# A change to a kernel

A Trainium2 kernel in raw Bass. Each change is traced through the code before it is run; then its result is given, and at the end why.

## The inputs

From the reference program:

~~~python
kernel_name = 'mk_decoder_postln_d1_seqx_r8_a140e9'
~~~

The reference program's inputs, by name, type and shape:

~~~text
x: float32 [32, 100, 128]
ctx_1024: float32 [32, 1444, 128]
L0_attn_W_r: float32 [128, 128]
L0_attn_b_r: float32 [128]
L0_attn_W_k: float32 [128, 128]
L0_attn_b_k: float32 [128]
L0_attn_W_v: float32 [128, 128]
L0_attn_b_v: float32 [128]
L0_attn_W_g: float32 [128, 128]
L0_attn_b_g: float32 [128]
L0_attn_W_o: float32 [128, 128]
L0_attn_b_o: float32 [128]
L0_attn_decay: float32 [16, 1, 1]
L0_attn_eta: float32 [16, 1, 1]
L0_attn_time_mix_r: float32 [1, 1, 128]
L0_attn_time_mix_k: float32 [1, 1, 128]
L0_attn_time_mix_v: float32 [1, 1, 128]
L0_attn_time_mix_g: float32 [1, 1, 128]
L0_attn_gn_weight: float32 [128]
L0_attn_gn_bias: float32 [128]
L0_xattn_Wq: float32 [128, 128]
L0_xattn_bq: float32 [128]
L0_xattn_Wk: float32 [128, 128]
L0_xattn_bk: float32 [128]
L0_xattn_Wv: float32 [128, 128]
L0_xattn_bv: float32 [128]
L0_xattn_Wo: float32 [128, 128]
L0_xattn_bo: float32 [128]
L0_ffn_gate_w: float32 [8, 128]
L0_ffn_gate_b: float32 [8]
L0_ffn_w1: float32 [8, 128, 128]
L0_ffn_b1: float32 [8, 128]
L0_ffn_w2: float32 [8, 128, 128]
L0_ffn_b2: float32 [8, 128]
L0_ffn_w3: float32 [8, 128, 128]
L0_ffn_b3: float32 [8, 128]
~~~

## The kernel

This version passes the check below. Parts that the changes do not touch are left out, as marked.

~~~python
from contextlib import ExitStack
import concourse.bass as bass
from concourse import mybir
F32 = mybir.dt.float32
BF16 = mybir.dt.bfloat16
I32 = mybir.dt.int32
U32 = mybir.dt.uint32
ALU = mybir.AluOpType
ACT = mybir.ActivationFunctionType
AX = mybir.AxisListType
RMAX = bass.bass_isa.ReduceOp.max
B, T, C = 32, 100, 128
H, D = 16, 8
S = 1444
# ... lines 15 to 17 left out
GT = G * T
Q4 = 4
NQ = H // Q4
# ... lines 21 to 27 stand in the diff
NU = KT * 2
SS = 3
NP = 6
MAXN = (D ** 0.5) * 2.0
SCORE_BOUND = 64.0
STEPS = 6
CW = 16
CHUNKS = tuple((t, min(CW, T - t)) for t in range(0, T, CW))
NCK = len(CHUNKS)
SPANS = ((0, 1), (1, 3), (3, NCK))
UNITS = tuple(u for lo, hi in SPANS for u in (*((w, c) for c in range(lo, hi) for w in (1, 2)),
                                              *((0, c) for c in range(lo, hi))))
FIRST = tuple(3 * lo for lo, _ in SPANS)
KV_UP_TO = tuple(3 * lo + 2 * (hi - lo) for lo, hi in SPANS)
ROWS = tuple((CW * lo, min(CW * hi, T)) for lo, hi in SPANS)
NSP = len(SPANS)
RING = 8
DEC_MIN = 0.75
NUN = len(UNITS)
GUNITS = tuple((3, c) for c in range(NCK))
XPARTS = ((0, 16), (16, 48), (48, 80), (80, T))
# ... lines 49 to 54 stand in the diff
def rows_of(t):
    return LAST if t == KT - 1 else 128
def build(nc, xT, ctxT, Wrkvg, mix, WoT, vec_c, bias_t, dec_in, eta_in,
          Wq, Wk, Wv, Wxo, gate_wT, gate_b, dec_all_in, headsel_in, mask_in, w1, w2, w3, b12, b3, ident_in, iota_in, out):
    with ExitStack() as ctx:
        def sb(name, shape, dt=F32):
            return ctx.enter_context(nc.sbuf_tensor(name, shape, dt))
        def sem(name):
            return ctx.enter_context(nc.semaphore(name))
        v_d = nc.dram_tensor("v_d", (B, 128, KT * H * VW), F32).ap()
        k_d = nc.dram_tensor("k_d", (B, C, S), F32).ap()
        ident = sb("ident", [128, 128])
        iota = sb("iota", [128, E])
        mix_s = sb("mix_s", [C, 4])
        mixc_s = sb("mixc_s", [C, 4])
        wo_s = sb("wo_s", [C, C])
        wog = sb("wog", [C, C])
        vecc = sb("vecc", [C, 9])
        bo2 = sb("bo2", [C, 1])
        bias_s = sb("bias_s", [T, 2, C])
        dec = sb("dec", [128, Q4])
        root_eta = sb("root_eta", [128, Q4])
        wq_s = sb("wq_s", [C, C])
        wk_s = sb("wk_s", [C, C])
        wv_s = sb("wv_s", [C, C])
        wxo_s = sb("wxo_s", [C, C])
# ... lines 81 to 87 stand in the diff
        flags = sb("flags", [1, 4], I32)
        headsel = sb("headsel", [C, H])
        headmask = sb("headmask", [C, Q4])
        qabs = sb("qabs", [C, B])
        kabs = sb("kabs", [C, 2])
        kbound = sb("kbound", [C, B])
        top_bound = sb("top_bound", [H, 1])
        xo = sb("xo", [128, B * C])
        arena = sb("arena", [128, ARENA])
        def view(off, n, dt=F32, rows=128):
            v = arena[0:rows, off:off + n]
            if dt != F32:
                v = v.bitcast(dt)
            return v
        at = [0]
        def carve(n):
            o = at[0]
            at[0] += n
            assert at[0] <= ARENA, at[0]
            return o
        def per_batch(v):
            return v.rearrange("p (b n) -> p b n", b=G)
        rkv = view(carve((T + 1) * 96), (T + 1) * 96).rearrange("p (t n) -> p t n", n=96)
        over_wkv = at[0]
        wkv = view(carve((T + 1) * 32), (T + 1) * 32).rearrange("p (t n) -> p t n", n=32)
        state = [view(carve(256), 256) for _ in range(2)]
# ... lines 114 to 119 left out
        ctx_s = [view(carve(S), S) for _ in range(2)]
        kbuf = [view(carve(S), S) for _ in range(2)]
        vbuf = [view(carve(KT * H * VW), KT * H * VW).rearrange("p (k h n) -> p k h n", k=KT, h=H) for _ in range(2)]
# ... lines 123 to 125 left out
        kT = [view(carve(S), S) for _ in range(2)]
        vst = [view(carve(KT * H * VW), KT * H * VW).rearrange("p (k n) -> p k n", k=KT) for _ in range(2)]
        qT = view(carve(B * T), B * T)
        qbd = [view(carve(Q4 * T), Q4 * T).rearrange("p (j t) -> p j t", j=Q4) for _ in range(2)]
        acc_s = view(carve(4 * T), 4 * T)
        rden = view(carve(H), H, rows=T)
# ... lines 132 to 137 stand in the diff
        w_prev = view(carve(4 * C), 4 * C).rearrange("p (w n) -> p w n", w=4)
        ev = [view(carve(CW * 32), CW * 32) for _ in range(NEV)]
        assert at[0] <= over_kT + 2 * S + 2 * KT * H * VW
        at[0] = over_kT + 2 * S + 2 * KT * H * VW
        ring = at[0]
        prod = [view(carve(320), 320).rearrange("p (h i j) -> p h i j", h=4, i=D) for _ in range(RING)]
# ... lines 144 to 148 left out
        prods = view(ring, RING * 320).rearrange("p (r n j) -> p r n j", r=RING, j=D + 2)
# ... lines 150 to 152 left out
        og = [view(carve(GT), GT) for _ in range(2)]
        x1T = [view(carve(GT), GT) for _ in range(2)]
        bst = view(carve(64), 64)
        bns1 = [view(carve(32), 32) for _ in range(2)]
        assert at[0] <= over_wkv
        at[0] = 0
        dif = [view(carve(UC), UC) for _ in range(2)]
# ... lines 160 to 170 left out
        x2T, h1, h2 = ([view(carve(GT), GT) for _ in range(2)] for _ in range(3))
        cwT = [view(carve(GT), GT, rows=E) for _ in range(2)]
        lg, top, topf, oh = (view(carve(G * E), G * E, rows=T).rearrange("p (b e) -> p b e", b=G) for _ in range(4))
        topi = view(carve(G * 8), G * 8, rows=T, dt=U32).rearrange("p (b e) -> p b e", b=G)
        sm3 = view(carve(128), 128, rows=T)
        ps = ctx.enter_context(nc.psum_tensor("ps", [128, 8, 512], F32))
# ... lines 177 to 180 left out
        xT_in = [sem(f"xT_in{i}") for i in range(4)]
        proj_done = sem("proj_done")
        evacuated = sem("evacuated")
        turned = sem("turned")
# ... lines 185 to 188 left out
        normed = sem("normed")
        early_in = sem("early_in")
        kk_done = sem("kk_done")
        gnb_posted = sem("gnb_posted")
        wog_ready = sem("wog_ready")
        chain = sem("chain")
# ... lines 195 to 208 stand in the diff
        clip_flag = sem("clip_flag")
        wkv_ready = sem("wkv_ready")
# ... lines 211 to 217 left out
        x1T_ready = sem("x1T_ready")
        q_posted = sem("q_posted")
# ... lines 220 to 226 stand in the diff
        scored = sem("scored")
        exp_done = sem("exp_done")
# ... lines 229 to 264 left out
        out_stored = [sem(f"out_stored{i}") for i in range(2)]
# ... lines 266 to 272 left out
        def passed(eng):
            eng.sem_inc(waits_passed, 1)
# ... lines 275 to 279 left out
                eng.wait_ge(sm, base + n[0])
            return link, n
# ... lines 282 to 290 stand in the diff
                sp.dma_start(xTt[:, 32 * (lo + 1):32 * (hi + 1)], xT[:, 32 * lo:32 * hi]).then_inc(xT_in[i], 16)
                if i == 0:
                    for dst, src in ((vecc, vec_c), (dec, dec_in), (root_eta, eta_in), (dec_all, dec_all_in)):
                        sp.dma_start(dst[:], src).then_inc(early_in, 16)
            for dst, src in ((ident, ident_in), (iota, iota_in), (wo_s, WoT), (bias_s, bias_t),
# ... lines 296 to 330 stand in the diff
            sp.dma_start(b12_s[:, :, :], b12).then_inc(experts_in, 16)
            sp.dma_start(b3_s[:, :], b3).then_inc(experts_in, 16)
            def next_k(b, u):
                sp.wait_ge(scored, NU * (b + 1))
                sp.wait_ge(kbound_ready, b + 1)
                passed(sp)
                load_k(b + 2, u)
            def next_v(b, u):
                sp.wait_ge(pv_done, NU * (b + 1))
                passed(sp)
                load_v(b + 2, u)
            with sp.Fori(0, B // 2 - 1) as i:
# ... lines 343 to 347 left out
            with sp.If(redo):
                sp.wait_ge(chore_taken, NCH * B)
                with sp.Fori(0, B) as b:
                    sp.wait_ge(g_taken, NCH * b + 1)
                    passed(sp)
                    sp.dma_start(kT[0][:, :], k_d[bass.ds(b, 1)].rearrange("o p n -> (o p) n")).then_inc(g_in, 16)
                    sp.dma_start(vst[0].rearrange("p k n -> p (k n)"),
                                 v_d[bass.ds(b, 1)].rearrange("o p n -> (o p) n")).then_inc(g_in, 16)
            with sp.Fori(0, NG // 2) as gg:
                for u in range(2):
                    g = gg * 2 + u
                    sp.wait_ge(out_ready, g + 1)
                    passed(sp)
                    sp.dma_start(out[bass.ds(g * G, G)].rearrange("b t n -> t b n"), fin[u][:, :, :]
                                 ).then_inc(out_stored[u], 16)
            for u in range(2):
# ... lines 364 to 407 stand in the diff
                nc.tensor.matmul(ps[:, u, 0:GT], wog[:], wkvT[:, g * GT:(g + 1) * GT], start=True, stop=True
                                 ).then_inc(o_posted, 1)
# ... lines 410 to 419 left out
            def q_projection(g, u):
# ... lines 421 to 423 left out
                for b in range(G):
                    last = nc.tensor.transpose(ps[:, 4 + u, b * T:(b + 1) * T], x1[:, g * G + b, :], ident[0:T, 0:T])
# ... lines 426 to 453 left out
            def scores(u, n):
                t, slot = n // 2, n % SS
                m = rows_of(t)
                for i in range(2):
                    lo = 32 * (2 * (n % 2) + i)
                    last = nc.tensor.matmul(ps[0:m, 2 * slot + i, 0:4 * T], kT[u][lo:lo + 32, t * 128:t * 128 + m],
                                            qbd[u][lo:lo + 32, :, :], start=True, stop=True)
                return last
            def pv_unit(u, n):
                m, un, t = rows_of(n // 2), n % 2, n // 2
                for j in range(4):
                    c = (8 * un + 2 * j) * VW
                    last = nc.tensor.matmul(ps[32 * j:32 * j + 2 * VW, 6, un * 200:un * 200 + 200],
                                            vst[u][0:m, t, c:c + 2 * VW],
                                            pexp[n % NP][0:m, j * 200:j * 200 + 200],
# ... lines 469 to 476 stand in the diff
                        pe.wait_ge(acc_copied, b)
                    if t == KT - 1:
                        passed(pe)
                    pv_unit(u, n).then_inc(pv_done, 1)
            def take_chore(b, name):
# ... lines 482 to 484 left out
                if not (isinstance(c, int) and c == 0):
                    pe.wait_ge(chore_taken, c)
# ... lines 487 to 493 stand in the diff
                        if not (first and n < SS):
                            pe.wait_ge(exp_done, NU * b + n - SS + 1)
                        if t == KT - 1:
                            passed(pe)
# ... lines 498 to 500 left out
                    elif not first:
                        pv_tile(b - 1, 1 - u, KT - 2 + t)
# ... lines 503 to 509 left out
            with nc.Fori(1, B // 2, engines=[pe.engine], hint_back_edge=True) as i:
                attention(2 * i, 0)
                attention(2 * i + 1, 1)
            for t in (KT - 2, KT - 1):
                pv_tile(B - 1, 1, t)
            pe.wait_ge(kbound_ready, B)
            nc.tensor.matmul(ps[0:H, 0, 0:B], headsel[:], kbound[:, :], start=True, stop=True).then_inc(bound_posted, 1)
            take_chore(B - 1, "sums")
            pe.wait_ge(bound_taken, 1)
            nc.tensor.transpose(ps[0:1, 0, 64:64 + H], top_bound[:, :], ident[0:H, 0:H]).then_inc(bound_posted, 1)
# ... lines 520 to 608 left out
            with pe.Fori(0, NG // 2 - 1) as gg:
                experts(gg * 2, 0, False)
                experts(gg * 2 + 1, 1, False)
            experts(NG - 2, 0, False)
# ... lines 613 to 623 stand in the diff
                if i >= NEV:
                    act.wait_ge(turned, i - NEV + 1)
                nc.scalar.activation(ev[i % NEV][:, 0:32 * n], src, ACT.Identity if w else ACT.Sigmoid,
                                     bias=vecc[:, 2 + w:3 + w]).then_inc(evacuated, 1)
            def square(k, after):
                lo, hi = ROWS[k]
                act.wait_ge(turned, KV_UP_TO[k])
                if k:
                    act.wait_ge(norm2_ready, k)
                    if after:
                        act.wait_ge(kk_done, k)
                nc.scalar.activation(sq[:, 0:64 * (hi - lo)].rearrange("p (t n) -> p t n", n=64),
                                     rkv[:, lo:hi, 32:96], ACT.Square).then_inc(kv_squared, 1)
            def root(k):
                lo, hi = ROWS[k]
                act.wait_ge(norm2_ready, k + 1)
                nc.scalar.activation(nrm[:, 8 * lo:8 * hi], nrm[:, 8 * lo:8 * hi], ACT.Sqrt).then_inc(norm_ready, 1)
# ... lines 641 to 644 left out
            def span(k, after=True):
                for i in range(FIRST[k], FIRST[k] + 3 * (SPANS[k][1] - SPANS[k][0])):
                    evacuate(i, *UNITS[i])
                square(k, after)
                if k == 0:
# ... lines 650 to 710 stand in the diff
            def x1T_copy(g, u):
                act.wait_ge(x1T_posted, g + 1)
                if g >= 2:
                    act.wait_ge(q_posted, g - 1)
                nc.scalar.activation(x1T[u][:, :], ps[:, 4 + u, 0:GT], ACT.Copy).then_inc(x1T_ready, 1)
            def x1_std(g):
                act.wait_ge(var_ready, g + 2)
                o = 32 * (g % 2)
                nc.scalar.activation(bst[0:T, o + 8:o + 12], bst[0:T, o:o + 8].rearrange("p (h n) -> p h n", n=2)[:, :, 1],
                                     ACT.Sqrt, bias=eps_s[0:T]).then_inc(std_ready, 1)
            def q_copy(g, u):
                act.wait_ge(q_posted, g + 1)
                nc.scalar.activation(qT[:, g * GT:(g + 1) * GT], ps[:, 6 + u, 0:GT], ACT.Identity, bias=vecc[:, 0:1]
# ... lines 724 to 732 left out
            def exps(b):
                first = isinstance(b, int) and b == 0
                for n in range(NU):
# ... lines 736 to 739 left out
                    nc.scalar.activation(pexp[n % NP][0:m, :].rearrange("p (a n) -> p a n", a=2),
                                         ps[0:m, 2 * (n % SS):2 * (n % SS) + 2, 0:4 * T], ACT.Exp,
                                         scale=float(D) ** -0.5).then_inc(exp_done, 1)
# ... lines 743 to 749 left out
            with act.If(redo):
                with act.Fori(0, B) as b:
                    for n in range(NU):
# ... lines 753 to 756 left out
                        nc.scalar.activation(pexp[n % NP][0:m, :], dif[n % 2][0:m, :], ACT.Exp,
                                             scale=float(D) ** -0.5).then_inc(g_exp, 1)
            def std(o):
                nc.scalar.activation(sm3[:, o + 40:o + 44],
                                     sm3[:, o + 32:o + 40].rearrange("p (h n) -> p h n", n=2)[:, :, 1],
                                     ACT.Sqrt, bias=eps_s[0:T]).then_inc(std3, 1)
# ... lines 763 to 765 left out
            def relus(g, u, first, last):
                for e in range(E + 1):
                    if e < E:
                        act.wait_ge(h1_posted, g * E + e + 1)
                        nc.scalar.activation(h1[e % 2][:, :], ps[:, 2 + e % 2, 0:GT], ACT.Relu,
                                             bias=b12_s[:, 0, e:e + 1]).then_inc(h1_ready, 1)
                    if e >= 1:
                        act.wait_ge(h2_posted, g * E + e)
                        act.wait_ge(h3_posted, g * E + e - 2 + 2)
                        nc.scalar.activation(h2[(e - 1) % 2][:, :], ps[:, 4 + (e - 1) % 2, 0:GT], ACT.Relu,
                                             bias=b12_s[:, 1, e - 1:e]).then_inc(h2_ready, 1)
# ... lines 777 to 788 left out
            with act.Fori(0, NG // 2 - 1) as gg:
                relus(gg * 2 + 1, 1, False, False)
                relus(gg * 2 + 2, 0, False, False)
            relus(NG - 1, 1, False, True)
            act.wait_ge(var3, 2 * NG)
# ... lines 794 to 800 stand in the diff
            may_clip = pool.value_load(flags[0:1, 0:1], min_val=0, max_val=1)
            with pool.If(may_clip):
                pool.sem_inc(rprod_ready, T)
            with pool.Else():
                def scale_r(m):
                    pool.wait_ge(turned, UNITS.index((0, 4 * m // CW)) + 1)
# ... lines 807 to 814 stand in the diff
                        pool.wait_ge(r_scaled, t // 4 + 1)
                    nc.gpsimd.tensor_tensor(
                        rprod.rearrange("p (h i j) -> p h i j", h=4, i=D),
# ... lines 818 to 823 stand in the diff
            redo = pool.value_load(flags[0:1, 1:2], min_val=0, max_val=1)
            with pool.If(redo):
                with pool.Fori(0, B) as b:
                    pool.wait_ge(g_rmax, b + 1)
                    passed(pool)
                    nc.gpsimd.partition_all_reduce(amax[:, :], rmax[:, :], 128, RMAX).then_inc(amax_ready, 1)
                    pool.wait_ge(amax_ready, b + 2)
                    passed(pool)
# ... lines 832 to 839 stand in the diff
            link, n = chained(dve, chain, 0)
            link(V.memset(xTt[:, 0:B], 0.0))
            link(V.memset(eps_s[:], 1e-5))
            link(V.memset(rkv[:, T:T + 1, :], 0.0))
# ... lines 844 to 847 left out
            link(V.tensor_scalar(mixc_s[:], mix_s[:], -1.0, 1.0, ALU.mult, ALU.add))
            V.tensor_tensor(w_now[:, :, :], wrkvg[:, :, :], mix_s[:].unsqueeze(2).broadcast_to([C, 4, C]),
                            ALU.mult).then_inc(mixed_w, 1)
            V.tensor_tensor(w_prev[:, :, :], wrkvg[:, :, :], mixc_s[:].unsqueeze(2).broadcast_to([C, 4, C]),
                            ALU.mult).then_inc(mixed_w, 1)
            def turn(i, w, c):
                t0, n = CHUNKS[c]
                dve.wait_ge(evacuated, i + 1)
                V.transpose(rkv[:, t0:t0 + n, 32 * w:32 * w + 32],
                            ev[i % NEV][:, 0:32 * n].rearrange("p (t n) -> p t n", n=32)).then_inc(turned, 1)
            def sum_squares(k):
                lo, hi = ROWS[k]
                dve.wait_ge(kv_squared, k + 1)
                V.tensor_reduce(nrm[:, 8 * lo:8 * hi], sq[:, 0:64 * (hi - lo)].rearrange("p (t d) -> p t d", d=D),
                                AX.X, ALU.add).then_inc(norm2_ready, 1)
            def norm(link, k):
                lo, hi = ROWS[k]
                n = hi - lo
                dve.wait_ge(norm_ready, k + 1)
                nv = nrm[:, 8 * lo:8 * hi]
                link(V.tensor_scalar_max(nv, nv, 1e-12))
                link(V.reciprocal(nv, nv))
                nv2 = nv.rearrange("p (t h) -> p t h", h=Q4)
                nv8 = nv.rearrange("p (t h) -> p t h", h=8)
                dve.wait_ge(sig_done, 3)
                link(V.tensor_tensor(nv2, nv2, root_eta[:].unsqueeze(1).broadcast_to([128, 2 * n, Q4]), ALU.mult))
                f = fk[:, 0:Q4 * n].rearrange("p (t h) -> p t h", h=Q4)
                link(V.tensor_tensor(f, nv8[:, :, 0:Q4], pw[:, lo:hi, :], ALU.mult))
                link(V.tensor_tensor(nv8[:, :, 0:Q4], nv8[:, :, 0:Q4], pwi[:, lo + 1:hi + 1, :], ALU.mult))
                dve.wait_ge(turned, KV_UP_TO[k])
                link(V.tensor_tensor(dk[:, lo:hi, :].rearrange("p t (h d) -> p t h d", d=D),
                                     rkv[:, lo:hi, 32:64].rearrange("p t (h d) -> p t h d", d=D),
                                     f.unsqueeze(3).broadcast_to([128, n, Q4, D]), ALU.mult))
                kv = rkv[:, lo:hi, 32:96].rearrange("p t (h d) -> p t h d", d=D)
                V.tensor_tensor(kv, kv, nv8.unsqueeze(3).broadcast_to([128, n, 8, D]), ALU.mult).then_inc(normed, 1)
            def neighbours(link, k):
                a, b = max(ROWS[k][0] - 1, 0), ROWS[k][1] - (k < NSP - 1)
                n = b - a
                dve.wait_ge(normed, k + 1)
                tmp = sq[:, 0:32 * n].rearrange("p (t n) -> p t n", n=32)
                link(V.tensor_tensor(tmp, rkv[:, a:b, 32:64], dk[:, a + 1:b + 1, :], ALU.mult))
                V.tensor_reduce(kk[:, a:b, :], tmp.rearrange("p t (h d) -> p t h d", d=D), AX.X, ALU.add
                                ).then_inc(kk_done, 1)
# ... lines 891 to 931 left out
            with dve.If(may_clip):
# ... lines 933 to 941 left out
                dve.sem_inc(chain, NSP)
                dve.wait_ge(normed, NSP)
                dve.wait_ge(turned, NUN)
                dve.sem_inc(recur, 1)
# ... lines 946 to 948 left out
                with dve.Fori(0, T) as t:
# ... lines 950 to 958 left out
                    dve.sem_inc(step_ss, 1)
# ... lines 960 to 962 left out
                    link(V.tensor_tensor(sth, sth, head(small[:, 0:4]), ALU.mult))
                    link(V.tensor_tensor(pr4, st4[0], over_i(vec_of(rkv, t, 0)), ALU.mult))
                    link(V.tensor_reduce(vec_of(wkv, t + 1, 0), pr4, AX.X, ALU.add))
                    assert n[0] == N_STEP, n
            with dve.Else():
# ... lines 968 to 970 left out
                def read_out(t):
                    dve.wait_ge(rprod_ready, t)
                    V.tensor_reduce(wkv[:, t, :].rearrange("p (h d) -> p h d", d=D),
                                    rprod.rearrange("p (h i j) -> p h i j", h=4, i=D), AX.X, ALU.add
                                    ).then_inc(recur, 1)
                def at(tile, t, o):
                    return tile[:, t, o:o + 32].rearrange("p (h d) -> p h d", d=D)
                def step(t):
                    u, p, base = t % 2, prod[t % RING], STEPS * t + 2 - (t > 0)
                    dve.wait_ge(recur, base - 1 - (t > 1))
                    V.tensor_tensor(p[:, :, :, 0:D], st4[u], over_i(at(dk, t + 1, 0)), ALU.mult).then_inc(recur, 1)
                    dve.wait_ge(recur, base - (t > 1))
                    V.tensor_tensor(up4, over_j(err), over_i(at(rkv, t, 32)), ALU.mult).then_inc(recur, 1)
                    V.scalar_tensor_tensor(p[:, :, :, D + 1], err, -1.0, kk[:, t, :].unsqueeze(2).broadcast_to(
# ... lines 985 to 991 stand in the diff
                        read_out(t)
                def turns(lo, hi):
                    for i in range(lo, hi):
                        turn(i, *UNITS[i])
                def kk_of(k):
                    neighbours(link, k)
                    dve.wait_ge(kk_done, k + 1)
                turns(0, 3)
                sum_squares(0)
                turns(3, 5)
                norm(link, 0)
                turns(5, 9)
                kk_of(0)
# ... lines 1005 to 1025 stand in the diff
            n_pre += NSP * (n_span + 1)
            dve.wait_ge(gnb_posted, 1)
            link, n = chained(dve, chain, n_pre)
            link(V.tensor_tensor(bo2[:], ps[:, 7, 0:1], vecc[:, 8:9], ALU.add))
            V.tensor_scalar(wog[:], wo_s[:], vecc[:, 6:7], None, ALU.mult).then_inc(wog_ready, 1)
# ... lines 1031 to 1042 left out
            for h in range(4):
                w = wkv[:, 1:T + 1, 8 * h:8 * h + 8]
                last = V.tensor_scalar(w, w, small[:, 64 + 2 * h:65 + 2 * h], small[:, 84 + h:85 + h],
                                       ALU.subtract, ALU.mult)
# ... lines 1047 to 1049 left out
            def gated(g, u):
# ... lines 1051 to 1053 left out
                V.scalar_tensor_tensor(og[u].rearrange("p (b t) -> p b t", b=G),
                                       ps[:, u, 0:GT].rearrange("p (b t) -> p b t", b=G), bo2[:],
                                       gT.rearrange("p (t b) -> p b t", b=B)[:, g * G:(g + 1) * G, :],
                                       ALU.add, ALU.mult).then_inc(og_ready, 1)
            def x1_stats(link, g, u):
# ... lines 1059 to 1061 left out
                    last = V.bn_stats(bns1[u][0:T, 6 * b:6 * b + 6], ps[0:T, 2 + u, b * C:(b + 1) * C])
                link(last)
                for b in range(G):
# ... lines 1065 to 1070 stand in the diff
                for b in range(G):
                    last = V.tensor_scalar(x1[:, g * G + b, :], ps[0:T, 2 + u, b * C:(b + 1) * C],
                                           bst[0:T, o + 2 * b:o + 2 * b + 1], bst[0:T, o + 12 + b:o + 13 + b],
                                           ALU.subtract, ALU.mult)
# ... lines 1075 to 1088 left out
            q_max(NG - 2)
            q_max(NG - 1)
# ... lines 1091 to 1097 stand in the diff
                V.tensor_tensor(kbound[:, bass.ds(b, 1)], kabs[:, u:u + 1], qabs[:, bass.ds(b, 1)], ALU.mult
                                ).then_inc(kbound_ready, 1)
            def spread_q(b, u):
                return V.tensor_tensor(qbd[u][:, :, :], qT[:, bass.ds(b * T, T)].unsqueeze(1).broadcast_to([C, Q4, T]),
                                       headmask[:].unsqueeze(2).broadcast_to([C, Q4, T]), ALU.mult)
            def take_sums(link):
                v = ps[0:T, 7, :].rearrange("p (h n) -> p h n", n=32)
                link(V.reciprocal(rden[:, :], v[:, :, D]))
                link(V.tensor_tensor(attn[:, :, :], v[:, :, 0:D], rden[:, :].unsqueeze(2).broadcast_to([T, H, D]),
                                     ALU.mult))
                return V.tensor_tensor(attn[:, :, :], attn[:, :, :],
                                       bias_s[:, 0, :].rearrange("p (h d) -> p h d", d=D), ALU.add)
            def take(b, name, link):
# ... lines 1111 to 1114 left out
                return V.tensor_tensor(x2in[:, bass.ds(b, 1), :].rearrange("p o n -> p (o n)"), ps[0:T, 7, 0:C],
                                       x1[:, bass.ds(b, 1), :].rearrange("p o n -> p (o n)"), ALU.add)
# ... lines 1117 to 1156 left out
            V.tensor_reduce(top_bound[:, :], ps[0:H, 0, 0:B], AX.X, ALU.max).then_inc(bound_taken, 1)
# ... lines 1158 to 1171 left out
            with dve.If(redo):
                with dve.Fori(0, B) as b:
                    spread_q(b, 0).then_inc(g_qbd, 1)
                    for n in range(NU):
                        un, m = n % 2, rows_of(n // 2)
                        dve.wait_ge(g_score1, NU * b + n + 1)
                        src = ps[0:m, 2 * (n % SS):2 * (n % SS) + 2, 0:4 * T]
                        dst = rmax[0:m, un * UC:(un + 1) * UC].rearrange("p (a n) -> p a n", a=2)
                        if n < 2:
                            V.tensor_copy(dst, src).then_inc(g_read, 1)
                        else:
                            dve.wait_ge(g_read, NU * b + n - 1)
                            V.tensor_tensor(dst, src, dst, ALU.max).then_inc(g_read, 1)
                    dve.wait_ge(g_read, NU * (b + 1))
                    dve.sem_inc(g_rmax, 1)
# ... lines 1187 to 1221 left out
            def prepare(link, g, u, part, done):
                def src(b):
# ... lines 1224 to 1226 left out
                elif part == 1:
                    normalise(link, src, x2[u], PRE, done).then_inc(x2_ready, 1)
# ... lines 1229 to 1271 left out
            def write_out(link, g, u, done):
                dve.wait_ge(out_stored[u], 8 * (g - u) + 16)
# ... lines 1274 to 1301 left out
            for freed in (h1_ready, h3_used, h3_posted):
                dve.sem_inc(freed, 2)
# ... lines 1304 to 1317 left out
def kernel(**inputs):
# ... lines 1319 to 1352 left out
    args = [nc.dram_tensor(n + "_dram", v.shape, mybir.dt.from_np(v.dtype), kind="ExternalInput").ap()
            for n, v in arrays.items()]
    args.append(nc.dram_tensor("out_dram", (B, T, C), F32, kind="ExternalOutput").ap())
# ... lines 1356 to 1358 left out
~~~

## The check

Each version is built for the chip and then run in the instruction-level simulator with its race detector on. The run must end, and the outputs must be finite and agree with the reference within bounds. A version can fail by a data race, a semaphore race, a deadlock, NaN or inf, wrong values, a read of memory that it has not written, or a refusal by the build. The simulator fills memory that was never written with NaN and refuses most reads of bytes that still belong to an earlier tile. The race detector takes semaphore waits and drains, with what follows from them, as order. Queue order serves between TensorE's matmuls and transposes, except in the row-tile case below; on another engine it does not order a compute instruction's write after an earlier compute instruction's read, whatever the distance. It also counts as data races, when nothing orders them, two engines on one PSUM bank and 32-partition quadrant, reads included; two matmuls from different row tiles of one tiling mode into one bank and quadrant; and two Pool instructions in which different Q7 cores both read or both write the same 16 partitions, the cores being counted from each operand's start partition. A wait on an engine's compute instruction covers its earlier compute instructions. Most reads of SBUF or PSUM bytes last written under another tensor's name are refused, padding included.

## Change 1, to the kernel above

~~~diff
--- before.py
+++ after.py
@@ -21,7 +21,7 @@
 KT = (S + 127) // 128
 LAST = S - (KT - 1) * 128
 VW = D + 1
-ARENA = 42080
+ARENA = 43524
 UC = 8 * T
 KC = (482, 482, 480)
 KV = 6
@@ -49,6 +49,32 @@
 XPART_OF = (0, 1, 1, 2, 2, 3, 3)
 NEV = 4
 NBK = 6
+EARLY = FIRST[2]
+NB3 = 3
+KEEP = 2
+ORDER = (*range(KEEP, B), *range(KEEP))
+def plan():
+    late, gate = list(range(EARLY, NUN)), list(range(NUN, NUN + NCK))
+    out = []
+    for p in range(B):
+        if p == B - KEEP:
+            out += [("unit", i) for i in gate]
+            gate = []
+        for half in range(2):
+            out += [("kv", p, 3 * half + i) for i in range(3)]
+            if late:
+                out.append(("unit", late.pop(0)))
+            elif gate and p >= B - KEEP - 4:
+                out.append(("unit", gate.pop(0)))
+        if p == 4:
+            out.append(("square", 2))
+        if p == 6:
+            out.append(("root", 2))
+    return out
+TURN_AT = {}
+for _k in range(NUN - EARLY):
+    TURN_AT.setdefault(max(2, int(2.42 * _k + 1.5)), []).append(EARLY + _k)
+SUMS2_AT, NORM2_AT, KK2_AT = 23, 30, 32
 CHORES = ((5, "sums"), (7, "attn"), (9, "out"))
 NCH = len(CHORES)
 CHORE = {name: i for i, (_, name) in enumerate(CHORES)}
@@ -81,7 +107,8 @@
         gw_s = sb("gw_s", [C, E])
         gb_s = sb("gb_s", [T, E])
         eps_s = sb("eps_s", [128, 1])
-        x1 = sb("x1", [T, B, C])
+        x1_all = sb("x1_all", [128, B * C])
+        x1 = x1_all[0:T, :].rearrange("p (b n) -> p b n", b=B)
         dec_all = sb("dec_all", [128, 2, H])
         clip_test = sb("clip_test", [128, 4, H])
         dec_eff = sb("dec_eff", [128, Q4])
@@ -132,6 +159,12 @@
         attn = view(carve(C), C, rows=T).rearrange("p (h d) -> p h d", h=H)
         attnT = view(carve(T), T)
         xTt = view(carve((T + 1) * B), (T + 1) * B)
+        ctx_s.append(view(carve(S), S))
+        kbuf.append(x1_all[:, 0:S])
+        vbuf.append(x1_all[:, S:S + KT * H * VW].rearrange("p (k h n) -> p k h n", k=KT, h=H))
+        vst4 = [x.rearrange("p k (h n) -> p k h n", h=H) for x in vst]
+        keys = [*kbuf, *kT]
+        vals = [*vbuf, *vst4]
         at[0] = over_kT
         wrkvg = view(carve(4 * C), 4 * C).rearrange("p (w n) -> p w n", w=4)
         w_now = view(carve(4 * C), 4 * C).rearrange("p (w n) -> p w n", w=4)
@@ -195,14 +228,14 @@
         step_ss = sem("step_ss")
         step_n = sem("step_n")
         recur = sem("recur")
-        act_recur = sem("act_recur")
+        minus_v_set = sem("minus_v_set")
         rprod_ready = sem("rprod_ready")
         r_scaled = sem("r_scaled")
         vbuf_set = sem("vbuf_set")
         kv_posted = sem("kv_posted")
         kv_copied = sem("kv_copied")
-        v_out = [sem(f"v_out{i}") for i in range(2)]
-        k_out = [sem(f"k_out{i}") for i in range(2)]
+        v_out = [sem(f"v_out{i}") for i in range(NB3)]
+        k_out = [sem(f"k_out{i}") for i in range(NB3)]
         v_in = [sem(f"v_in{i}") for i in range(2)]
         k_in = [sem(f"k_in{i}") for i in range(2)]
         clip_sig = sem("clip_sig")
@@ -220,7 +253,9 @@
         q_ready = sem("q_ready")
         qabs_ready = sem("qabs_ready")
         qbd_ready = sem("qbd_ready")
-        ctx_in = [sem(f"ctx_in{i}") for i in range(2)]
+        ctx_in = [sem(f"ctx_in{i}") for i in range(NB3)]
+        kept_out = sem("kept_out")
+        kept_set = sem("kept_set")
         chore_posted = sem("chore_posted")
         chore_taken = sem("chore_taken")
         amax_ready = sem("amax_ready")
@@ -282,9 +317,8 @@
         N_STEP = 13
         @block.sync
         def _(sp):
-            def load_ctx(b, u):
-                sp.dma_start(ctx_s[u][:, :], ctxT[bass.ds(b, 1)].rearrange("o c n -> (o c) n")
-                             ).then_inc(ctx_in[u], 16)
+            def load_ctx(p):
+                sp.dma_start(ctx_s[p % NB3][:, :], ctxT[ORDER[p]]).then_inc(ctx_in[p % NB3], 16)
             for dst, src in ((wrkvg, Wrkvg), (mix_s[:], mix)):
                 sp.dma_start(dst, src).then_inc(wrkvg_in, 16)
             for i, (lo, hi) in enumerate(XPARTS):
@@ -296,35 +330,31 @@
                              (wq_s, Wq), (wk_s, Wk), (wv_s, Wv), (wxo_s, Wxo), (gw_s, gate_wT),
                              (gb_s, gate_b), (headsel, headsel_in), (headmask, mask_in)):
                 sp.dma_start(dst[:], src).then_inc(consts_in, 16)
-            load_ctx(0, 0)
-            load_ctx(1, 1)
-            def store_kv(b, u, nxt):
-                sp.wait_ge(kv_posted, KV * (b + 1))
-                passed(sp)
-                load_ctx(nxt, u)
-                sp.wait_ge(kv_copied, KV * (b + 1) + 3)
-                passed(sp)
-                sp.dma_start(v_d[bass.ds(b, 1)].rearrange("o p n -> (o p) n"),
-                             vbuf[u].rearrange("p k h n -> p (k h n)")).then_inc(v_out[u], 16)
-                sp.wait_ge(kv_copied, KV * (b + 2))
-                passed(sp)
-                sp.dma_start(k_d[bass.ds(b, 1)].rearrange("o p n -> (o p) n"), kbuf[u][:, :]).then_inc(k_out[u], 16)
+            for p in range(NB3):
+                load_ctx(p)
+            for p in range(B):
+                u = p % NB3
+                if p + NB3 < B:
+                    sp.wait_ge(kv_posted, KV * (p + 1))
+                    load_ctx(p + NB3)
+                if p < B - KEEP:
+                    sp.wait_ge(kv_copied, KV * p + 3)
+                    sp.dma_start(v_d[ORDER[p]], vbuf[u].rearrange("p k h n -> p (k h n)")).then_inc(v_out[u], 16)
+                    sp.wait_ge(kv_copied, KV * (p + 1))
+                    sp.dma_start(k_d[ORDER[p]], kbuf[u][:, :]).then_inc(k_out[u], 16)
             def load_k(b, u):
                 sp.dma_start(kT[u][:, :], k_d[bass.ds(b, 1)].rearrange("o p n -> (o p) n")).then_inc(k_in[u], 16)
             def load_v(b, u):
                 sp.dma_start(vst[u].rearrange("p k n -> p (k n)"),
                              v_d[bass.ds(b, 1)].rearrange("o p n -> (o p) n")).then_inc(v_in[u], 16)
-            with sp.Fori(0, B // 2 - 1) as i:
-                store_kv(2 * i, 0, 2 * i + 2)
-                store_kv(2 * i + 1, 1, 2 * i + 3)
-            store_kv(B - 2, 0, 0)
-            store_kv(B - 1, 1, 1)
-            sp.wait_ge(proj_done, NUN + NCK)
-            for u in range(2):
-                sp.wait_ge(v_out[u], 8 * B + 16)
-                sp.wait_ge(k_out[u], 8 * B + 16)
-                load_k(u, u)
-                load_v(u, u)
+            for u in range(NB3):
+                sp.wait_ge(v_out[u], 16 * len(range(u, B - KEEP, NB3)))
+                sp.wait_ge(k_out[u], 16 * len(range(u, B - KEEP, NB3)))
+            sp.wait_ge(kv_copied, KV * B)
+            for b in range(KEEP):
+                sp.dma_start(v_d[b], vst[b].rearrange("p k n -> p (k n)")).then_inc(kept_out, 16)
+                sp.dma_start(k_d[b], kT[b][:, :]).then_inc(kept_out, 16)
+            sp.wait_ge(kept_out, 32 * KEEP)
             sp.wait_ge(qabs_ready, NG)
             for dst, src in zip(wexp, (w1, w2, w3)):
                 sp.dma_start(dst[:, :, :], src.rearrange("e d o -> d e o")).then_inc(experts_in, 16)
@@ -364,44 +394,52 @@
                 sp.wait_ge(out_stored[u], 16 * (NG // 2 + 1))
         @block.tensor
         def _(pe):
-            def project_kv(b, u):
-                pe.wait_ge(ctx_in[u], 8 * (b - u) + 16)
-                for i in range(3):
-                    pe.wait_ge(kv_copied, KV * b + i + 1)
+            def project_kv(p, part):
+                u, i = p % NB3, part % 3
+                if part == 0:
+                    pe.wait_ge(ctx_in[u], 16 * (p // NB3 + 1))
+                if p == 0:
+                    pe.wait_ge(evacuated, part + 1 + (NBK if part < EARLY - NBK else 0))
+                else:
+                    pe.wait_ge(kv_copied, KV * (p - 1) + part + 1)
+                if part < 3:
                     for t in range(4 * i, 4 * i + 4):
                         m = rows_of(t)
                         last = nc.tensor.matmul(ps[0:m, i, t % 4 * C:(t % 4 + 1) * C],
                                                 ctx_s[u][:, t * 128:t * 128 + m], wv_s[:], start=True, stop=True)
                     last.then_inc(kv_posted, 1)
-                for i in range(3):
-                    pe.wait_ge(kv_copied, KV * b + 3 + i + 1)
+                else:
                     o = sum(KC[:i])
                     nc.tensor.matmul(ps[:, 3 + i, 0:KC[i]], wk_s[:], ctx_s[u][:, o:o + KC[i]], start=True,
                                      stop=True).then_inc(kv_posted, 1)
             def project(i, w, c):
                 t0, n = CHUNKS[c]
-                if i >= NBK:
+                if i >= EARLY:
+                    pe.wait_ge(evacuated, i)
+                elif i >= NBK:
                     pe.wait_ge(evacuated, i - NBK + 1)
-                o = ps[:, i % NBK, 0:32 * n]
+                o = ps[:, i % NBK if i < EARLY else 7, 0:32 * n]
                 nc.tensor.matmul(o, w_now[:, w, :], xTt[:, 32 * (t0 + 1):32 * (t0 + 1 + n)], start=True, stop=False)
                 nc.tensor.matmul(o, w_prev[:, w, :], xTt[:, 32 * t0:32 * (t0 + n)], start=False, stop=True
                                  ).then_inc(proj_done, 1)
             pe.wait_ge(mixed_w, 2)
-            for i, (w, c) in enumerate(UNITS):
+            for i in range(EARLY):
+                w, c = UNITS[i]
                 if w == 1:
                     pe.wait_ge(xT_in[XPART_OF[c]], 16)
                 project(i, w, c)
             pe.wait_ge(consts_in, 16 * 12)
             pe.wait_ge(early_in, 16 * 4)
+            for part in range(2, 4):
+                pe.wait_ge(xT_in[part], 16)
+            for what, *of in plan():
+                if what == "kv":
+                    project_kv(*of)
+                elif what == "unit":
+                    project(of[0], *(*UNITS, *GUNITS)[of[0]])
+            pe.wait_ge(evacuated, NUN + NCK)
             nc.tensor.matmul(ps[:, 7, 0:1], wo_s[:], vecc[:, 7:8], start=True, stop=True).then_inc(gnb_posted, 1)
-            pe.wait_ge(evacuated, NUN)
-            with pe.Fori(0, B // 2) as i:
-                project_kv(2 * i, 0)
-                project_kv(2 * i + 1, 1)
-            pe.wait_ge(kv_copied, KV * (B + 1))
-            for i, (w, c) in enumerate(GUNITS):
-                project(NUN + i, w, c)
-            pe.wait_ge(evacuated, NUN + NCK)
+            pe.wait_ge(kv_copied, KV * B)
             def output_projection(g, u):
                 if g >= 2:
                     pe.wait_ge(og_ready, g - 1)
@@ -469,8 +507,8 @@
                                             start=(n == 0), stop=(n >= NU - 2), skip_group_check=True)
                 return last
             def pv_tile(b, u, t):
-                if t == 0:
-                    pe.wait_ge(v_in[u], 8 * (b - u) + 16)
+                if t == 0 and not (isinstance(b, int) and b < KEEP):
+                    pe.wait_ge(v_in[u], 8 * (b - u))
                 for n in (2 * t, 2 * t + 1):
                     pe.wait_ge(exp_done, NU * b + n + 1)
                     if n == 0 and not (isinstance(b, int) and b == 0):
@@ -487,7 +525,8 @@
                 chore(name).then_inc(chore_posted, 1)
             def attention(b, u):
                 first = isinstance(b, int) and b == 0
-                pe.wait_ge(k_in[u], 8 * (b - u) + 16)
+                if not (isinstance(b, int) and b < KEEP):
+                    pe.wait_ge(k_in[u], 8 * (b - u))
                 pe.wait_ge(qbd_ready, b + 1)
                 for t in range(KT):
                     for n in (2 * t, 2 * t + 1):
@@ -613,11 +652,13 @@
             experts(NG - 1, 1, True)
         @block.scalar
         def _(act):
-            def evacuate(i, w, c):
+            def evacuate(i, w, c, after=True):
                 t0, n = CHUNKS[c]
                 act.wait_ge(proj_done, i + 1)
-                src = ps[:, i % NBK, 0:32 * n]
+                src = ps[:, i % NBK if i < EARLY else 7, 0:32 * n]
                 if w == 3:
+                    if i == NUN and after:
+                        act.wait_ge(kk_done, NSP)
                     nc.scalar.activation(gT[:, 32 * t0:32 * (t0 + n)], src, ACT.Silu, bias=vecc[:, 5:6]
                                          ).then_inc(evacuated, 1)
                     return
@@ -650,61 +691,61 @@
                     act.wait_ge(sig_done, 2)
                     nc.scalar.activation(root_eta[:], root_eta[:], ACT.Sqrt).then_inc(sig_done, 1)
                 root(k)
-            def copy_kv(b, u, part):
-                act.wait_ge(kv_posted, KV * b + part + 1)
-                if part == 0:
-                    act.wait_ge(v_out[u], 8 * (b - u) + 16)
-                if part == 3:
-                    act.wait_ge(k_out[u], 8 * (b - u) + 16)
+            def copy_kv(p, part):
+                kept = p >= B - KEEP
+                u = ORDER[p] + NB3 if kept else p % NB3
+                act.wait_ge(kv_posted, KV * p + part + 1)
+                if not kept and p >= NB3:
+                    if part == 0:
+                        act.wait_ge(v_out[u], 16 * (p // NB3))
+                    if part == 3:
+                        act.wait_ge(k_out[u], 16 * (p // NB3))
                 if part < 3:
                     n = 4 if part < 2 else 3
-                    last = nc.scalar.activation(vbuf[u][:, 4 * part:4 * part + n, :, 0:D],
+                    last = nc.scalar.activation(vals[u][:, 4 * part:4 * part + n, :, 0:D],
                                                 ps[:, part, 0:n * C].rearrange("p (k h d) -> p k h d", k=n, d=D), ACT.Copy)
                     if part == 2:
-                        last = nc.scalar.activation(vbuf[u][0:LAST, KT - 1, :, 0:D],
+                        last = nc.scalar.activation(vals[u][0:LAST, KT - 1, :, 0:D],
                                                     ps[0:LAST, 2, 384:512].rearrange("p (h d) -> p h d", d=D), ACT.Copy)
                 else:
                     o, w = sum(KC[:part - 3]), KC[part - 3]
-                    last = nc.scalar.activation(kbuf[u][:, o:o + w], ps[:, part, 0:w], ACT.Identity, bias=vecc[:, 1:2])
+                    last = nc.scalar.activation(keys[u][:, o:o + w], ps[:, part, 0:w], ACT.Identity, bias=vecc[:, 1:2])
                 last.then_inc(kv_copied, 1)
+            def follow(events, after):
+                for what, *of in events:
+                    if what == "kv":
+                        p, part = of
+                        if p == B - KEEP and part == 0:
+                            act.wait_ge(turned, NUN)
+                            for x in vst4:
+                                nc.scalar.activation(x[:, 0:KT - 1, :, D], vbuf[0][:, 0:KT - 1, :, D], ACT.Copy)
+                                nc.scalar.activation(x[:, KT - 1, :, :], vbuf[0][:, KT - 1, :, :], ACT.Copy).then_inc(kept_set, 1)
+                            act.wait_ge(kept_set, KEEP)
+                        copy_kv(p, part)
+                    elif what == "unit":
+                        evacuate(of[0], *(*UNITS, *GUNITS)[of[0]], after)
+                    elif what == "square":
+                        square(of[0], after)
+                    else:
+                        root(of[0])
             act.wait_ge(vbuf_set, 1)
             act.wait_ge(clip_flag, 1)
             may_clip = act.value_load(flags[0:1, 0:1], min_val=0, max_val=1)
+            events = plan()
+            cut = events.index(("kv", B - KEEP - 5, 0))
             with act.If(may_clip):
-                for k in range(NSP):
-                    span(k, False)
+                span(0, False)
+                span(1, False)
+                follow(events[:cut], False)
                 with act.Fori(0, T) as t:
                     act.wait_ge(step_ss, t + 1)
                     nc.scalar.activation(small[:, 8:12], small[:, 4:8], ACT.Sqrt, scale=1.0 / MAXN ** 2
                                          ).then_inc(step_n, 1)
-                with act.Fori(0, B // 2) as i:
-                    for u in range(2):
-                        for part in range(KV):
-                            copy_kv(2 * i + u, u, part)
-                for i, (w, c) in enumerate(GUNITS):
-                    evacuate(NUN + i, w, c)
+                follow(events[cut:], False)
             with act.Else():
-                def minus_v(m):
-                    act.wait_ge(normed, 1 + sum(4 * m + 4 >= hi for _, hi in ROWS[:-1]))
-                    if m >= 2:
-                        act.wait_ge(recur, STEPS * (4 * m - 4))
-                    dst = prods[:, 4 * (m % 2):4 * (m % 2) + 4, :, D]
-                    nc.scalar.activation(dst, rkv[:, 4 * m + 1:4 * m + 5, 64:96], ACT.Copy, scale=-1.0
-                                         ).then_inc(act_recur, 1)
                 span(0)
                 span(1)
-                minus_v(0)
-                minus_v(1)
-                span(2)
-                minus_v(2)
-                parts = [(b, part) for b in range(B) for part in range(KV)]
-                ahead = T // 4 - 3
-                for m in range(ahead):
-                    minus_v(m + 3)
-                    for b, part in parts[len(parts) * m // ahead:len(parts) * (m + 1) // ahead]:
-                        copy_kv(b, b % 2, part)
-                for i, (w, c) in enumerate(GUNITS):
-                    evacuate(NUN + i, w, c)
+                follow(events, True)
             act.wait_ge(var_ready, 1)
             nc.scalar.activation(small[:, 80:84], small[:, 64:72].rearrange("p (h n) -> p h n", n=2)[:, :, 1],
                                  ACT.Sqrt, bias=eps_s[:]).then_inc(std_ready, 1)
@@ -794,7 +835,7 @@
             std(POST)
         @block.gpsimd
         def _(pool):
-            for u in range(2):
+            for u in range(NB3):
                 last = nc.gpsimd.memset(vbuf[u][:, :, :, :], 1.0)
             last.then_inc(vbuf_set, 1)
             pool.wait_ge(clip_flag, 1)
@@ -807,8 +848,17 @@
                     r4 = rkv[:, 4 * m:4 * m + 4, 0:32].rearrange("p t (h d) -> p t h d", d=D)
                     nc.gpsimd.tensor_tensor(r4, r4, pw[:, 4 * m + 1:4 * m + 5, :].unsqueeze(3).broadcast_to(
                         [128, 4, Q4, D]), ALU.mult).then_inc(r_scaled, 1)
+                def minus_v(m):
+                    pool.wait_ge(normed, 1 + sum(4 * m + 4 >= hi for _, hi in ROWS[:-1]))
+                    if m >= 2:
+                        pool.wait_ge(recur, STEPS * (4 * m - 4))
+                    nc.gpsimd.tensor_scalar(prods[:, 4 * (m % 2):4 * (m % 2) + 4, :, D],
+                                            rkv[:, 4 * m + 1:4 * m + 5, 64:96], -1.0, None, ALU.mult
+                                            ).then_inc(minus_v_set, 1)
                 pool.wait_ge(normed, 1)
+                minus_v(0)
                 scale_r(0)
+                minus_v(1)
                 for t in range(1, T + 1):
                     pool.wait_ge(recur, STEPS * t + 2 - (t == T))
                     if t % 4 == 1:
@@ -818,6 +868,8 @@
                         state[t % 2].rearrange("p (h i j) -> p h i j", h=4, i=D),
                         rkv[:, t - 1, 0:32].rearrange("p (h d) -> p h d", d=D).unsqueeze(2).broadcast_to(
                             [128, 4, D, D]), ALU.mult).then_inc(rprod_ready, 1)
+                    if t % 4 == 0 and 8 <= t + 4 < T:
+                        minus_v(t // 4 + 1)
                     if t % 4 == 2 and t + 2 < T:
                         scale_r((t + 2) // 4)
             pool.wait_ge(flag_ready, 1)
@@ -832,8 +884,7 @@
         @block.vector
         def _(dve):
             V = nc.vector
-            dve.sem_inc(kv_copied, KV)
-            for stored in (*v_out, *k_out, *out_stored):
+            for stored in out_stored:
                 dve.sem_inc(stored, 16)
             dve.sem_inc(amax_ready, 1)
             dve.sem_inc(g_taken, 1)
@@ -985,7 +1036,7 @@
                         [128, 4, D]), ALU.mult, ALU.mult).then_inc(recur, 1)
                     dve.wait_ge(recur, base + 2)
                     V.tensor_tensor(state[1 - u][:, :], state[u][:, :], upd, ALU.subtract).then_inc(recur, 1)
-                    dve.wait_ge(act_recur, t // 4 + 1)
+                    dve.wait_ge(minus_v_set, t // 4 + 1)
                     dve.wait_ge(recur, base + 3)
                     V.tensor_reduce(err, p[:, :, :, :], AX.X, ALU.add).then_inc(recur, 1)
                     if t:
@@ -1005,21 +1056,19 @@
                 sum_squares(1)
                 dve.sem_inc(recur, 1)
                 V.tensor_scalar(err, at(rkv, 0, 64), -1.0, None, ALU.mult).then_inc(recur, 1)
-                step(0)
-                step(1)
-                norm(link, 1)
-                kk_of(1)
-                turns(9, 11)
-                for t in range(2, 7):
+                for t in range(T):
                     step(t)
-                    turns(2 * t + 7, 2 * t + 9)
-                sum_squares(2)
-                step(7)
-                step(8)
-                norm(link, 2)
-                kk_of(2)
-                for t in range(9, T):
-                    step(t)
+                    if t == 1:
+                        norm(link, 1)
+                        kk_of(1)
+                    for i in TURN_AT.get(t, ()):
+                        turn(i, *UNITS[i])
+                    if t == SUMS2_AT:
+                        sum_squares(2)
+                    if t == NORM2_AT:
+                        norm(link, 2)
+                    if t == KK2_AT:
+                        kk_of(2)
                 read_out(T)
                 assert n[0] == NSP * (n_span + 1)
                 dve.wait_ge(recur, T * STEPS + 2)
@@ -1065,6 +1114,9 @@
                     last = V.bn_aggr(bst[0:T, o + 2 * b:o + 2 * b + 2], bns1[u][0:T, 6 * b:6 * b + 6])
                 last.then_inc(var_ready, 1)
             def x1_norm(link, g, u):
+                if g == 0:
+                    dve.wait_ge(v_out[NB3 - 1], 16 * len(range(NB3 - 1, B - KEEP, NB3)))
+                    dve.wait_ge(k_out[NB3 - 1], 16 * len(range(NB3 - 1, B - KEEP, NB3)))
                 dve.wait_ge(std_ready, g + 2)
                 o = 32 * u
                 link(V.reciprocal(bst[0:T, o + 12:o + 16], bst[0:T, o + 8:o + 12]))
@@ -1091,7 +1143,10 @@
             base2 += n[0]
             V.memset(ps[:, 6, :], 0.0).then_inc(acc_cleared, 1)
             def score_bound(b, u, base):
-                dve.wait_ge(k_in[u], 8 * (b - u) + 16)
+                if isinstance(b, int) and b < KEEP:
+                    dve.wait_ge(kv_copied, KV * B)
+                else:
+                    dve.wait_ge(k_in[u], 8 * (b - u))
                 V.tensor_reduce(kabs[:, u:u + 1], kT[u][:, :], AX.X, ALU.max, apply_absolute_value=True
                                 ).then_inc(chain, 1)
                 dve.wait_ge(chain, base + 1)
~~~

### Trace

1. Hunks in order.
- ARENA 42080→43524.
- New plan tables: EARLY, NB3, KEEP, ORDER, plan(), TURN_AT.
- x1 becomes a view of x1_all.
- Third ctx_s; kbuf[2] and vbuf[2] sit on x1_all; keys/vals append kT and vst.
- Semaphores: act_recur→minus_v_set; v_out, k_out, ctx_in have three slots; kept_out and kept_set are new.
- SP: unrolled stores, batches 0 and 1 stored from kT/vst, initial loads gone.
- PE: kv and late/gate projections interleave; late ones use bank 7.
- PE attention skips the k_in and v_in waits for b<2.
- ACT: plan-driven follow; minus_v leaves.
- Pool: memsets three vbufs, takes minus_v.
- DVE: kv_copied/v_out/k_out seeds gone; turns, sums and norms spread over steps; x1_norm waits on stores; score_bound waits kv_copied for b<2.

2. Constants. T=100 and CW=16 give NCK=7, 21 units, FIRST=(0,3,9), EARLY=9, ROWS (0,16),(16,48),(48,100), KV_UP_TO=(2,7,17). KT=12, LAST=36.

3. Space. The arena grows by exactly S=1444 words, the new `ctx_s.append(view(carve(S), S))`. Bytes per partition: arena 174096, x1_all 16384, xo 16384, constants before x1 (ident, wo, wog, bias, four weights, small ones) about 4.8 KB, dec_all 128, clip_test 256, others about 380. With E taken as 8 the sum is about 212440, and rounding small tensors to 32 bytes adds about 250. The Trainium skill gives 224 KiB less 16 KiB of scratch, about 208 KiB. It fits by a thin margin; E itself is on a line left out, so a small doubt stays.

4. PE banks. For p=0, `evacuated, part + 1 + (NBK if part < EARLY - NBK else 0)`: parts 0–2 wait for 7, 8, 9 (units 6–8 last used banks 0–2); parts 3–5 wait for 4–6. Later p waits kv_copied 6(p-1)+part+1, the copy out of that bank. Unit i≥9 in bank 7 waits evacuated≥i, so the previous reader is done. The gnb matmul in bank 7 waits 28. No two engines meet in a bank.

5. Plan order. p=0..5 each hold two late units: 9,10; ...; 17,18; 19,20. square(2) follows p=4, root(2) follows p=6. Gate units take eight slots in p=26..29, so all seven are gone before p=30. PE and ACT walk the same list.

6. Does DVE against ACT deadlock? TURN_AT puts units 9..20 at t=2,3,6,8,11,13,16,18,20,23,25,28. ACT square(2) waits turned≥17, met at t=18 (unit 16). Unit 18, turned at t=23, was evacuated before square(2). sum_squares(2) at 23 needs kv_squared 3, available; root(2) then needs norm2_ready 3; unit 20 (t=28) is evacuated in p=5; norm(2) at 30 needs root. evacuate(i) waits turned≥i-3, e.g. evacuate(20) wants 17. ACT at gate unit 21 waits kk_done 3, from t=32, which needs only earlier ACT work. There is no cycle.

7. Are late rows ready in time? normed 3 comes at t=30 for rows 48+, kk[47:100] at t=32; first use is at t=40 for the rows, by minus_v with m=11, and at t=47 for kk. Unit 17 (r rows 48+) turns at t=20, scale_r(12) runs at t=46 and waits turned 18.

8. minus_v on Pool. `rkv[:, 4*m+1:4*m+5, 64:96]` by -1.0 in SBUF, [128,4,32] on both sides, legal there. m=0,1 before the loop; at t=4 m=2 wants recur 24 where Pool already passed 26; at t=8 m=3 reads row 16 and waits normed 2; at t=40 m=11 waits normed 3; at t=92 m=24 reads rows 97..100, row 100 being zeroed by DVE. DVE step t waits minus_v_set t//4+1, at most 25, and 25 are issued. Slots 0–3 are overwritten for m=2 only after step 3's reduce: increments number 7+6t after step t, so 25 after step 3, and Pool's loop wait of 26 covers it. All operands start at partition 0, so each core keeps its own partitions. No Pool step waits on a DVE step that needs it.

9. Stores. ctx_s[u] is reloaded after kv_posted 6(p+1). The v store waits kv_copied 6p+3, the k store 6(p+1). ACT refills at p≥3 after v_out[u]≥16(p//3); p=3 wants 16, the store of p=0. Each semaphore has one DMA in flight. Final counts are len(range(u,30,3))=10, so 160 each. With the seeds removed, every kv_copied count is unseeded consistently.

10. Kept batches. At p=30 ACT overwrites kT/vst, where w_now, w_prev and ev lie. The gate evacuations waited proj_done through 28, so PE's weight reads are over; `act.wait_ge(turned, NUN)` ends the ev reads. Is the copy of vbuf[0]'s last tile a same-engine read after write? copy_kv(27,2) wrote it; PE's (28,2) waited kv_copied 165 and ACT waited that kv_posted, so order exists. Column D and rows 36–127 are 1.0 from the memset. `act.wait_ge(kept_set, KEEP)` orders these fills before the data copies. Every byte of vst and kT is then written, all under the name arena.

11. Consumers. PE waits kv_copied 192 before output projections, so attention 0 and 1 are covered. The first reload, b=2, lifts k_in[0] to 16, and the wait is 8·2=16; b=3,u=1 gives 16 too. SP waits kept_out 64 (four DMAs) before it reloads kT. score_bound waits 192 for an integer b<2; its calls are left out, but DVE has by then followed PE results posted after that wait.

12. x1. x1_norm at g=0 waits 160 on v_out[2] and k_out[2], so the DMA reads of x1_all end first, and with them the ACT writes. Readers of x1 take bytes written under x1_all.

13. gT. ACT now writes it from mid-recurrence. Its address is left out. The old code wrote it after recur 552, while dk, kk and prods were still in use, so an alias with those is implausible; kk_done NSP covers sq and the ev reads. This stays a moderate doubt. xT parts 2 and 3 are waited for before late units.

14. Weighing. No printed line yields a fault. The riskiest new access is ACT writing kT/vst over w_now and ev at p=30; `act.wait_ge(turned, NUN)` with the gate units' proj_done waits closes it. Residual risks are the thin SBUF margin and the hidden gT alias. The forecast is a pass.

Verdict before the run: it passes the check (chance of passing: 80 in 100).

### Result

The version passed the check. It also gave the right result on a Trainium2 chip.

## Why change 1 passed

A near version failed with a data race:

~~~text
RaceCondition: Single-core race (core 0)
READ(arena) without proper synchronization with prior op WRITE(arena) which is Activation instruction #249, but this READ is only synchronized with Activation instructions through #248. The current op is SDMA packets on HWDGE queue of SP (qSPDynamicHW) engines 0,1,2,3,4,5,6,7,8,9,10,11,12,13,14,15 (#114 on engine 0).
Prior Instruction I-4350 : ACT Activation wait:S[turned]>=21 out=[dt.float32@arena_set+29584:[[43524, 128], [9, 192]]] in=[dt.float32@arena_set+19608:[[43524, 128], [9, 192]], 0, 1, 0] func=ActivationFunctionType.Copy 
[cut]
~~~

From that version to this one:

~~~diff
--- before.py
+++ after.py
@@ -256,4 +256,5 @@
         ctx_in = [sem(f"ctx_in{i}") for i in range(NB3)]
         kept_out = sem("kept_out")
+        kept_set = sem("kept_set")
         chore_posted = sem("chore_posted")
         chore_taken = sem("chore_taken")
@@ -350,4 +351,5 @@
                 sp.wait_ge(v_out[u], 16 * len(range(u, B - KEEP, NB3)))
                 sp.wait_ge(k_out[u], 16 * len(range(u, B - KEEP, NB3)))
+            sp.wait_ge(kv_copied, KV * B)
             for b in range(KEEP):
                 sp.dma_start(v_d[b], vst[b].rearrange("p k n -> p (k n)")).then_inc(kept_out, 16)
@@ -717,5 +719,7 @@
                             act.wait_ge(turned, NUN)
                             for x in vst4:
-                                nc.scalar.activation(x[:, :, :, D], vbuf[0][:, :, :, D], ACT.Copy)
+                                nc.scalar.activation(x[:, 0:KT - 1, :, D], vbuf[0][:, 0:KT - 1, :, D], ACT.Copy)
+                                nc.scalar.activation(x[:, KT - 1, :, :], vbuf[0][:, KT - 1, :, :], ACT.Copy).then_inc(kept_set, 1)
+                            act.wait_ge(kept_set, KEEP)
                         copy_kv(p, part)
                     elif what == "unit":
~~~

The weak spot is the pair of kept batches. ACT writes them straight into `kT` and `vst`, and SP then stores those buffers to DRAM. In the store loop SP waits on `kv_copied` only for `p < B - KEEP`, so its last such wait is KV·30 = 180. The added `sp.wait_ge(kv_copied, KV * B)` raises this to 192, past every kept copy and the fills issued before them.

The near version lacked that line. Its message names an ACT Copy right after `turned>=21`, writing 192 elements per partition (12 tiles × 16 heads) at step 9. That is the column fill `x[:, :, :, D]`, likely of `vst4[0]`, the first in the loop. The racing read is an SP-queue DMA, likely the `v_d[b]` store, ordered only through Activation #248. That is likely the copy of p=29, part 5, which makes the count 180; the fill is #249. The deciding rule is the message's and the check's: a DMA read of another engine's write needs a semaphore path from the write.

The other difference fills the last tile whole, including columns 0 to 7 of rows 36 to 127, which the near version did not write. Part 2 then rewrites rows 0 to 35, so `act.wait_ge(kept_set, KEEP)` orders the two writes. A version without only that wait: not run.

The trace in hindsight. The forecast was right, but the trace never tested the pair that decided the near version. Step 9 stops at the stores of the first 30 batches, step 11 quotes PE's 192 and SP's 64 on `kept_out`, and no step names `sp.wait_ge(kv_copied, KV * B)` ahead of the kept stores. Step 10 comes nearest, with `kept_set`, yet that wait orders only ACT against itself, and the step's other waits order ACT, PE and DVE among themselves, not SP after ACT. Step 14 ranks the ACT overwrite at p=30 first and leaves SP's read of the result out.

Step 5 is false in "Gate units take eight slots": eight slots exist in p=26 to 29 and seven are taken.

Step 3's `E`, step 11's `score_bound` calls and step 13's `gT` address rested on left-out lines. The pass settles the SBUF fit and, for the simulator's race detector, the `gT` doubt.

To carry over. When a change lets an engine write final data directly into a buffer that a DMA then stores, check that the DMA's queue waits for the last of those writes, fills included, and not only for the counts of the earlier batches.
